# A change to a kernel

A Trainium2 kernel in raw Bass. Each change is traced through the code before it is run; then its result is given, and at the end why.

## The inputs

From the reference program:

~~~python
kernel_name = 'mk_adaln_d2_jaxref_r8_ba14d4'
~~~

The reference program's inputs, by name, type and shape:

~~~text
L0_attn_x: float32 [32, 256, 128]
L0_attn_Wq: float32 [128, 128]
L0_attn_Wk: float32 [128, 128]
L0_attn_Wv: float32 [128, 128]
L0_attn_Wo: float32 [128, 128]
L0_attn_ln_g: float32 [128]
L0_attn_ln_b: float32 [128]
L0_attn_head_scales: float32 [8]
L0_attn_head_dirs: float32 [8, 3]
L0_ffn_gate_w: bfloat16 [32, 128]
L0_ffn_bias: float32 [32]
L0_ffn_W1: bfloat16 [32, 128, 64]
L0_ffn_W3: bfloat16 [32, 128, 64]
L0_ffn_W2: bfloat16 [32, 64, 128]
L0_ffn_sw1: bfloat16 [64, 128]
L0_ffn_sw3: bfloat16 [64, 128]
L0_ffn_sw2: bfloat16 [128, 64]
L0_c: float32 [32, 128]
L0_wmod: float32 [128, 768]
L1_attn_Wk: float32 [128, 128]
L1_attn_bk: float32 [128]
L1_attn_Wq: float32 [128, 128]
L1_attn_bq: float32 [128]
L1_attn_Wv: float32 [128, 128]
L1_attn_bv: float32 [128]
L1_attn_Wbeta: float32 [16, 128]
L1_attn_bbeta: float32 [16]
L1_attn_conv_k: float32 [128, 4]
L1_attn_conv_q: float32 [128, 4]
L1_attn_conv_v: float32 [128, 4]
L1_attn_rms_w: float32 [8]
L1_attn_Wout: float32 [128, 128]
L1_attn_bout: float32 [128]
L1_ffn_norm_scale: float32 [128]
L1_ffn_w_router: float32 [8, 128]
L1_ffn_w_up: float32 [8, 704, 128]
L1_ffn_w_down: float32 [8, 128, 352]
L1_c: float32 [32, 128]
L1_wmod: float32 [128, 768]
~~~

## The kernel

This version passes the check below. Parts that the changes do not touch are left out, as marked.

~~~python
from contextlib import ExitStack
import numpy as np
import concourse.bass as bass
from concourse import mybir
F32 = mybir.dt.float32
BF16 = mybir.dt.bfloat16
U32 = mybir.dt.uint32
ALU = mybir.AluOpType
ACT = mybir.ActivationFunctionType
AX = mybir.AxisListType
B, T, D = 32, 256, 128
N = B * T
LN_EPS = 1e-5
RMS_EPS = 1e-6
CH = 512
# ... lines 16 to 26 left out
E1, HID, K1 = 8, 352, 2
# ... lines 28 to 56 left out
    at = 128 * np.arange(T // 128)[None, :] + p[:, None] + 1.0
# ... lines 58 to 75 left out
    at, out = 0, {}
# ... lines 77 to 93 left out
    def sems(self, names, tag=""):
        made = {n: self.nc.alloc_semaphore(f"{self.name}_{n}{tag}") for n in names.split()}
        self.taken += made.values()
        return Named(made)
# ... lines 98 to 160 left out
RC = CH // SLOT
class Rstd:
    STEPS = 7
# ... lines 164 to 182 left out
def load_phase(nc, dram, g):
    SIDE = PAR * TILES
    LAST = NCH // PAR - 1
    ROOT = Rstd.STEPS
    with Scope(nc, "load") as s:
        rows = s.sb("rows", [128, 4, PAR, TILES, D])
        unit = s.sb("unit", [128, PAR, TILES, D])
# ... lines 190 to 197 left out
        shift = s.sb("shift", [128, 2, 2 * SIDE])
# ... lines 199 to 207 left out
        both = range(PAR)
# ... lines 209 to 269 left out
        def _(act):
# ... lines 271 to 282 left out
            def norm2(i):
                run = i + 1
                act.wait_ge(c.shift, run + 1)
                for par in both:
# ... lines 287 to 289 left out
                    for r in range(TILES):
                        j = SIDE + par * TILES + r
                        last = nc.scalar.activation(unit2[:, par, r, :], token[par][:, 128 * r:128 * r + 128], ACT.Identity,
                                                    scale=y[:, run % 2, j:j + 1], bias=shift[:, run % 2, j:j + 1])
                    last.then_inc(k[par].unit2, 1)
            def affine(i):
                for par in both:
                    act.wait_ge(k[par].by_channel2, i + 1)
                    nc.scalar.activation(g.xnT[:, cols(i, par)], channel2[par][:, :], ACT.Identity,
                                         scale=ln[:, 0:1], bias=ln[:, 1:2]).then_inc(k[par].xn, 1)
# ... lines 300 to 308 left out
        def _(dve):
# ... lines 310 to 321 left out
            def roots(run, first, done):
                some = slice(first, 2 * SIDE)
                dve.wait_ge(c.stats, done)
                if run > 0:
                    dve.wait_ge(c.shift, run)
                for j in range(first, 2 * SIDE):
                    last = nc.vector.bn_aggr(moments[:, j, :], stats[:, j, :])
                last.then_inc(c.moments, 1)
                dve.wait_ge(c.moments, run + 1)
                nc.vector.tensor_scalar(v[:, some], moments[:, some, 1], LN_EPS, None, ALU.add).then_inc(c.v, 1)
                dve.wait_ge(c.v, run + 1)
                if run > 1:
                    for par in both:
                        dve.wait_ge(k[par].unit, min(run + 1, LAST + 1))
                        dve.wait_ge(k[par].unit2, run - 1)
                root = y[:, run % 2, some]
                nc.vector.tensor_scalar(root.bitcast(mybir.dt.int32), v[:, some].bitcast(mybir.dt.int32),
                                        -0.5, Rstd.MAGIC, ALU.mult, ALU.add).then_inc(c.guess, 1)
                dve.wait_ge(c.guess, run + 1)
                refine_roots(nc, dve, root, t[:, some], v[:, some], c.newton, ROOT * run)
                dve.wait_ge(c.newton, ROOT * (run + 1))
                nc.vector.scalar_tensor_tensor(shift[:, run % 2, some], moments[:, some, 0], -1.0, root, ALU.mult, ALU.mult)\
                    .then_inc(c.shift, 1)
# ... lines 345 to 386 left out
def attention_phase(nc, dram, g):
    with Scope(nc, "attn") as s:
# ... lines 389 to 513 left out
        def _(act):
            act.wait_ge(k.cleared, 2)
            def geo_exps(b, par, gr):
# ... lines 517 to 519 left out
                for n in range(1, KB):
                    nc.scalar.activation(p_geo[:, gr, EARLY_OFF[n]:EARLY_OFF[n + 1]],
                                         kp_wide[:, par, gr, 0:n, :].rearrange("p n i -> p (n i)"), ACT.Exp,
                                         scale=geo_cols[:, par, 0, n, gr:gr + 1], bias=geo_cols[:, par, 1, n, gr:gr + 1])
# ... lines 524 to 749 left out
class Chain:
    def __init__(self, eng, sem, per, it):
        self.eng, self.sem, self.per, self.it, self.n = eng, sem, per, it, 0
    def __call__(self, ins, wait=True):
# ... lines 754 to 758 left out
    def done(self):
        self.eng.wait_ge(self.sem, self.per * self.it + self.n)
TILES = CH // 128
ROW = D + E0
def route_phase(nc, dram, g):
    SIDE = PAR * TILES
    CHOICES = SIDE * K0
    LAST = NCH // PAR - 1
# ... lines 767 to 769 left out
    with Scope(nc, "route") as s:
        gate_w = s.sb("gate_w", [128, E0], BF16)
        gate_wf = s.sb("gate_wf", [128, E0])
        bias = s.sb("bias", [128, E0])
        iota = s.sb("iota", [128, CAP], BF16)
        before = s.sb("before", [128, 128], BF16)
# ... lines 776 to 779 left out
        unit = s.sb("unit", [128, PAR * CH])
        turned_var = s.sb("turned_var", [128, PAR * RC, SLOT])
        root_v = s.sb("root_v", [128, PAR * RC])
        root_y = s.sb("root_y", [128, PAR * RC])
        root_t = s.sb("root_t", [128, PAR * RC])
        inv = s.sb("inv", [128, PAR * CH])
        rows = s.sb("rows", [128, 2, SIDE, ROW])
# ... lines 787 to 805 left out
        mid = s.ps("mid", (128, PAR * CH))
# ... lines 807 to 813 left out
        STEPS = 2 * SIDE + 11
        MASKED = 2 * SIDE + 5
        ROOT = Rstd.STEPS
# ... lines 817 to 840 left out
        def _(pe):
# ... lines 842 to 863 left out
            def count(i):
# ... lines 865 to 901 left out
        def _(act):
# ... lines 903 to 906 left out
            def modulate(i):
                act.wait_ge(c.unit, i + 1)
                for j in range(PAR * BPC):
                    b = i * (PAR * BPC) + j
                    last = nc.scalar.activation(g.xnT[:, bass.ds(b * T, T)], unit[:, j * T:(j + 1) * T], ACT.Identity,
                                                scale=g.mod[:, 0, 4, bass.ds(b, 1)], bias=g.mod[:, 0, 3, bass.ds(b, 1)])
# ... lines 913 to 924 left out
            def weigh(i):
                at = i % 2
# ... lines 927 to 974 left out
            nc.vector.tensor_copy(before[:, :], g.t("before")).then_inc(c.consts, 1)
# ... lines 976 to 1073 left out
def experts_phase(nc, dram, g):
    LAST = E0 // PAR - 1
    AHEAD = 8
    with Scope(nc, "exp") as s:
# ... lines 1078 to 1085 left out
        rows = s.sb("rows", [128, E0 * ROW])
# ... lines 1087 to 1126 left out
        def _(pe):
# ... lines 1128 to 1134 left out
            def make_up(i):
# ... lines 1136 to 1138 left out
                for half in range(2):
                    for par in range(PAR):
                        at = (half * PAR + par) * 128
# ... lines 1142 to 1233 left out
def project_phase(nc, dram, g):
    LEAD = CONV - 1
    HEADS = H1
    SUMS = PAR * TILES * HEADS
    ROOT = Rstd.STEPS
    SIDE = PAR * TILES
    RING = 4
    with Scope(nc, "proj") as s:
# ... lines 1242 to 1244 left out
        bias = s.sb("bias", [128, 4])
        taps = s.sb("taps", [128, 3, CONV])
        last_bias = s.sb("last_bias", [128, 3])
        rows = s.sb("rows", [128, PAR, 2, TILES, D])
# ... lines 1249 to 1251 left out
        root_y = s.sb("root_y", [128, SIDE + 2 * SUMS])
        root_t = s.sb("root_t", [128, SIDE + 2 * SUMS])
        shift = s.sb("shift", [128, PAR * TILES])
        unit = s.sb("unit", [128, PAR, TILES, D])
# ... lines 1256 to 1266 left out
        sums = s.ps("sums", (128, 512))
# ... lines 1268 to 1274 left out
        LAST = NCH // PAR - 1
        cols = lambda i, par: bass.ds(i * (PAR * CH) + par * CH, CH)
        both = range(PAR)
# ... lines 1278 to 1409 left out
        def _(act):
            act.wait_ge(c.wide, 2)
            act.wait_ge(c.zeroed, 1)
            def norm(i):
                act.wait_ge(c.shift, i + 1)
                for par in both:
# ... lines 1416 to 1418 left out
                    for r in range(TILES):
                        j = par * TILES + r
                        last = nc.scalar.activation(unit[:, par, r, :], front[par][:, 128 * r:128 * r + 128], ACT.Identity,
                                                    scale=root_y[:, j:j + 1], bias=shift[:, j:j + 1])
                    last.then_inc(k[par].unit, 1)
            def modulate(i):
                for par in both:
# ... lines 1426 to 1428 left out
                    for j in range(BPC):
                        b = i * (PAR * BPC) + par * BPC + j
                        last = nc.scalar.activation(h3[:, par, j * T:(j + 1) * T], front[par][:, j * T:(j + 1) * T],
                                                    ACT.Identity, scale=g.mod[:, 1, 1, bass.ds(b, 1)],
                                                    bias=g.mod[:, 1, 0, bass.ds(b, 1)])
                    last.then_inc(k[par].modulated, 1)
            def pads(i, n):
                for par in both:
# ... lines 1437 to 1446 left out
                    nc.scalar.activation(kept[n][:, cols(i, par)], result[:, :], ACT.Identity, scale=taps[:, n, LEAD:CONV],
                                         bias=last_bias[:, n:n + 1])\
# ... lines 1449 to 1478 left out
            def tap_values(i):
                for tap in range(LEAD):
                    for par in both:
# ... lines 1482 to 1485 left out
                        nc.scalar.activation(tapped[:, use % RING], pad[:, par, 2, :, tap:tap + T], ACT.Copy,
                                             scale=taps[:, 2, tap:tap + 1]).then_inc(c.tapped, 1)
# ... lines 1488 to 1508 left out
        def _(dve):
# ... lines 1510 to 1535 left out
            def roots(run, norm, lengths):
                some = slice(0 if norm is not None else SIDE, SIDE + 2 * SUMS if lengths is not None else SIDE)
                if norm is not None:
                    dve.wait_ge(c.moments, norm + 1)
                    nc.vector.tensor_scalar(root_v[:, 0:SIDE], moments[:, :, 1], LN_EPS, None, ALU.add).then_inc(c.norm_v, 1)
                    dve.wait_ge(c.norm_v, norm + 1)
                if lengths is not None:
                    for par in both:
                        dve.wait_ge(k[par].sums0, lengths + 1)
                        dve.wait_ge(k[par].sums1, lengths + 1)
                    if lengths > 0:
                        dve.wait_ge(c.length, 3 * lengths)
                    nc.vector.tensor_scalar(root_v[:, SIDE:], sums[:, 0:2 * SUMS], 1e-30, None, ALU.max).then_inc(c.own, 1)
                    dve.wait_ge(c.own, lengths + 1)
                nc.vector.tensor_scalar(root_y[:, some].bitcast(mybir.dt.int32), root_v[:, some].bitcast(mybir.dt.int32),
                                        -0.5, Rstd.MAGIC, ALU.mult, ALU.add).then_inc(c.guess, 1)
                dve.wait_ge(c.guess, run + 1)
                refine_roots(nc, dve, root_y[:, some], root_t[:, some], root_v[:, some], c.newton, ROOT * run)
                dve.wait_ge(c.newton, ROOT * (run + 1))
                if norm is not None:
                    nc.vector.scalar_tensor_tensor(shift[:, :], moments[:, :, 0], -1.0, root_y[:, 0:SIDE], ALU.mult, ALU.mult)\
                        .then_inc(c.shift, 1)
            def convolve(i, n):
                for tap in range(LEAD):
                    for par in both:
                        done = (k[par].conv0, k[par].conv1)[n]
                        if tap == 0:
                            dve.wait_ge((k[par].padded0, k[par].padded1)[n], i + 1)
                        else:
                            dve.wait_ge(done, LEAD * i + tap)
                        out = kept[n][:, cols(i, par)].rearrange("p (b t) -> p b t", t=T)
                        nc.vector.scalar_tensor_tensor(out, pad[:, par, n, :, tap:tap + T], taps[:, n, tap:tap + 1], out,
                                                       ALU.mult, ALU.add).then_inc(done, 1)
            def invert(i):
# ... lines 1570 to 1572 left out
                nc.vector.tensor_tensor(flat, root_v[:, SIDE:], root_y[:, SIDE:], ALU.mult).then_inc(c.length, 1)
# ... lines 1574 to 1579 left out
                nc.vector.tensor_tensor(queries, queries, g.t("inv_weight_t")[:, None, :]
                                        .to_broadcast([128, HEADS * PAR * BPC, T // 128]), ALU.mult).then_inc(c.inv_made, 1)
            def scale(i, n, par):
# ... lines 1583 to 1609 left out
        def _(pool):
            def sum_rows(i):
                for par in both:
                    pool.wait_ge(k[par].rows_in, 32 * (i + 1))
                    nc.gpsimd.tensor_tensor(rows[:, par, 0], rows[:, par, 0], rows[:, par, 1], ALU.add).then_inc(k[par].summed, 1)
# ... lines 1615 to 1636 left out
            def values(i):
                for par in both:
                    pool.wait_ge(k[par].sig, i + 1)
                    v = g.vT[:, cols(i, par)]
                    nc.gpsimd.tensor_tensor(v, sig[:, par, :], v, ALU.mult).then_inc(k[par].v_part, 1)
                for par in both:
                    pool.wait_ge(k[par].v_part, i + 1)
                    pool.wait_ge(k[par].rate, i + 1)
                    v = g.vT[:, cols(i, par)]
                    nc.gpsimd.tensor_tensor(v, v, rate[:, i % 2, par, :], ALU.mult).then_inc(k[par].v_done, 1)
# ... lines 1647 to 1655 left out
def delta_phase(nc, dram, g):
# ... lines 1657 to 1661 left out
    QUAD = 4
# ... lines 1663 to 1668 left out
    with Scope(nc, "delta") as s:
        W = s.sb("W", [128, RING, DH1, B])
        sW = s.sb("sW", [128, RING, COLS])
        A = s.sb("A", [128, 8, COLS])
# ... lines 1673 to 1679 left out
        k = s.sems("zeroed product overlap cut less pairs_ready b_in v_in scaled A m3 out_made evac")
        by_half = [s.sems("m1 u m2 W", h) for h in range(2)]
# ... lines 1682 to 1707 left out
        def _(pe):
# ... lines 1709 to 1715 left out
            def values(i, pp, h):
                group = 2 * i + pp // 4
                if pp % 4 == 0 and h == 0:
                    pe.wait_ge(k.v_in, group + 1)
                moving = v_own[:, group % AHEAD, :, 2 * (pp % 4):2 * (pp % 4) + 2, some(h)].rearrange("p d t b -> p t d b")
                nc.tensor.matmul(corrections(h, pp % 2), g.t("same_head"), moving, start=True, stop=False)
# ... lines 1722 to 1753 left out
        def _(act):
            def rates(i, group):
# ... lines 1756 to 1759 left out
                nc.scalar.activation(b_ps[group % 2][:, 0:GT * B].rearrange("p (t b) -> p t b", b=B),
                                     by_token(g.bT, first, GT), ACT.Copy).then_inc(k.b_in, 1)
            def own_values(group, d):
# ... lines 1763 to 1765 left out
                ins = nc.scalar.activation(v_own[:, group % AHEAD, d], by_token(g.vT, GT * group, GT), ACT.Copy,
                                           scale=g.t("less_own")[:, d:d + 1])
                if d == DH1 - 1:
                    ins.then_inc(k.v_in, 1)
            def scale(step):
# ... lines 1771 to 1773 left out
                nc.scalar.activation(sW[:, step % RING, :], W[:, step % RING].rearrange("p d b -> p (d b)"), ACT.Copy,
                                     scale=g.t("step")[:, bass.ds(step, 1)]).then_inc(k.scaled, 1)
# ... lines 1776 to 1807 left out
        def _(dve):
# ... lines 1809 to 1832 left out
            def change(i, pp, h):
                pair = 8 * i + pp
                dve.wait_ge(by_half[h].u, pair + 1)
                key = by_token(g.kT, 2 * pair, 2)[:, :, None, some(h)].to_broadcast([128, 2, DH1, HALF])
# ... lines 1837 to 1869 left out
        def _(pool):
# ... lines 1871 to 1877 left out
            def body(i):
                for t in range(BODY):
# ... lines 1880 to 1886 left out
                    if t % QUAD == QUAD - 1:
# ... lines 1888 to 1892 left out
                        sums = A[:, first:first + QUAD].rearrange("p t (d b) -> p t d b", d=DH1)
                        query = by_token(g.qT, step - (QUAD - 1), QUAD)[:, :, None, :].to_broadcast([128, QUAD, DH1, B])
                        nc.gpsimd.tensor_tensor(m3[:, t // QUAD % 2], sums, query, ALU.mult).then_inc(k.m3, 1)
            bodies(pool, body)
def mix_phase(nc, dram, g):
    I32 = mybir.dt.int32
    HEADS = H1
    SIDE = PAR * TILES
    ROOT = Rstd.STEPS
    RMS, NORM, HEAD = slice(0, SIDE), slice(SIDE, 2 * SIDE), slice(2 * SIDE, 2 * SIDE + SIDE * HEADS)
    ROUTE = 17
    MASKED = 14
# ... lines 1905 to 1910 stand in the diff
        per_channel = s.sb("per_channel", [128, 3])
        sq = s.sb("sq", [128, 2, PAR, CH])
# ... lines 1913 to 1915 left out
        root_y = s.sb("root_y", [128, 2, HEAD.stop])
        root_t = s.sb("root_t", [128, HEAD.stop])
        shift = s.sb("shift", [128, 2, SIDE])
# ... lines 1919 to 1921 left out
        mixed = s.sb("mixed", [128, PAR, CH])
        unit = s.sb("unit", [128, PAR, TILES, D])
        h4 = s.sb("h4", [128, PAR, CH])
        rows = s.sb("rows", [128, 2, PAR, TILES, K1, ROW1])
        ids = s.sb("ids", [128, N // 128, K1], U32)
        slot = s.sb("slot", [128, N // 128 * K1], U32)
# ... lines 1928 to 1937 left out
        before = s.sb("before", [128, 128], BF16)
# ... lines 1939 to 1941 left out
        best = s.sb("best", [128, SIDE, K1])
# ... lines 1943 to 1945 left out
        onehot = s.sb("onehot", [128, SIDE, K1, E1])
        mask = s.sb("mask", [128, SIDE + 1, E1], BF16)
        less = s.sb("less", [128, SIDE, E1 + K1])
        ex = s.sb("ex", [128, SIDE, E1 + K1])
        total = s.sb("total", [128, SIDE])
        place = s.sb("place", [128, SIDE, E1])
        own = s.sb("own", [128, SIDE, K1, E1])
        place_of = s.sb("place_of", [128, SIDE, K1])
        base = s.sb("base", [128, E1])
        mid = [s.ps(f"mid{par}") for par in range(PAR)]
        front = [s.ps(f"front{par}") for par in range(PAR)]
        rowt = [s.ps(f"rowt{par}") for par in range(PAR)]
        small = s.ps("small")
        sums = s.ps("sums")
        head_sums, narrow_ps, row_sums = sums[:, 0:128], sums[:, 128:256], sums[:, 256:256 + SIDE]
        logits, counts = small[:, 0:SIDE * E1], small[:, SIDE * E1:(2 * SIDE + 1) * E1]
        c = s.sems("w_in w_ready x_first x_rest up_in up_scaled down_in consts picks region filled spare_in fills_in table ids_made"
                   " heads heads_read row_sums sums_read norm_v guess newton shift stats moments narrow narrow_out"
# ... lines 1964 to 1970 stand in the diff
        @block.sync
        def _(sp):
            for dst, name in ((w_out[:, :], "w1_out"), (router[:, :], "router"), (per_channel[:, :], "cols1")):
                sp.dma_start(dst, dram[name]).then_inc(c.w_in, 16)
            sp.dma_start(g.keptT[:, 0:PAR * CH], g.x_kept[:, 0:PAR * CH]).then_inc(c.x_first, 16)
# ... lines 1976 to 1989 left out
        def _(pe):
            pe.wait_ge(c.w_ready, 2)
            pe.wait_ge(c.consts, 5)
# ... lines 1993 to 2000 stand in the diff
                        first = par * TILES + r
                        last = nc.tensor.matmul(head_sums[:, first:first + 128 - SIDE + 1:SIDE], sq[:, 0, par, 128 * r:128 * r + 128],
                                                g.t("same_head")[:, 0:128:DH1], start=True, stop=True)
                last.then_inc(c.heads, 1)
            def narrow(i):
                pe.wait_ge(c.newton, ROOT * (i + 1))
                if i > 0:
                    pe.wait_ge(c.narrow_out, i)
                nc.tensor.transpose(narrow_ps, root_y[:, i % 2, HEAD], g.t("ident")).then_inc(c.narrow, 1)
            def widen(i):
                pe.wait_ge(c.narrow_out, i + 1)
                for par in both:
                    if i > 0:
                        pe.wait_ge(k[par].mixed, i)
                    for r in range(TILES):
                        last = nc.tensor.matmul(mid[par][:, 128 * r:128 * r + 128], pick[:, par * TILES + r, :], inv_t[:, :],
                                                start=True, stop=True)
                    last.then_inc(k[par].wide, 1)
            def project_out(i, par):
                pe.wait_ge(k[par].on, i + 1)
                nc.tensor.matmul(mid[par][:, :], w_out[:, :], on[:, par, :], start=True, stop=True).then_inc(k[par].out_made, 1)
# ... lines 2022 to 2030 left out
            def channels(i, par):
                pe.wait_ge(k[par].unit, i + 1)
                for r in range(TILES):
                    last = nc.tensor.transpose(front[par][:, 128 * r:128 * r + 128], unit[:, par, r, :], g.t("ident"))
                last.then_inc(k[par].by_channel, 1)
            def router_and_rows(i):
                if i > 0:
                    pe.wait_ge(c.counted, i)
                for par in both:
                    pe.wait_ge(k[par].modulated, i + 1)
                    if i > 0:
                        pe.wait_ge(k[par].rows_read, i)
# ... lines 2043 to 2048 left out
            def sum_rows(i):
                if i > 0:
                    pe.wait_ge(c.sums_read, i)
                for par in both:
                    pe.wait_ge(k[par].sq2, i + 1)
                    for r in range(TILES):
                        j = par * TILES + r
                        last = nc.tensor.matmul(row_sums[:, j:j + 1], sq[:, 1, par, 128 * r:128 * r + 128],
                                                g.t("ones")[:, 0:1], start=True, stop=True)
                last.then_inc(c.row_sums, 1)
            def count(i):
# ... lines 2060 to 2065 left out
                nc.tensor.matmul(counts, before[:, :], flat, start=True, stop=False)
                for d in range(1, SIDE + 1):
                    last = nc.tensor.matmul(counts[:, d * E1:WIDTH], ones[:, :], flat[:, 0:WIDTH - d * E1],
# ... lines 2069 to 2089 stand in the diff
                    back(b + 1)
                if 0 <= b <= LAST:
                    sum_rows(b)
# ... lines 2093 to 2099 stand in the diff
                for par in both:
                    nc.scalar.activation(sq[:, 0, par, :], g.vT[:, cols(i, par)], ACT.Square).then_inc(k[par].sq0, 1)
            def narrow(i):
# ... lines 2103 to 2106 left out
                nc.scalar.activation(inv_t[:, :], narrow_ps, ACT.Copy).then_inc(c.narrow_out, 1)
            def norm(i):
                act.wait_ge(c.shift, i + 1)
                for par in both:
                    act.wait_ge(k[par].by_token, i + 1)
                    if i > 0:
                        act.wait_ge(k[par].by_channel, i)
# ... lines 2114 to 2121 stand in the diff
                if i > 0:
                    act.wait_ge(k[par].x_added, i)
                nc.scalar.activation(mixed[:, par, :], mid[par][:, :], ACT.Identity, bias=per_channel[:, 1:2])\
                    .then_inc(k[par].mixed, 1)
            def modulate(i, par):
# ... lines 2127 to 2130 left out
                for j in range(BPC):
                    b = i * (PAR * BPC) + par * BPC + j
                    last = nc.scalar.activation(h4[:, par, j * T:(j + 1) * T], front[par][:, j * T:(j + 1) * T],
                                                ACT.Identity, scale=g.mod[:, 1, 4, bass.ds(b, 1)],
                                                bias=g.mod[:, 1, 3, bass.ds(b, 1)])
                last.then_inc(k[par].modulated, 1)
            def square(i):
                if i > 0:
                    act.wait_ge(c.row_sums, i)
                for par in both:
                    act.wait_ge(k[par].modulated, i + 1)
# ... lines 2142 to 2148 stand in the diff
                        act.wait_ge(done, 16 * SIDE * K1 // 2 * (i - 1))
                for r in range(TILES):
# ... lines 2151 to 2157 stand in the diff
                nc.scalar.activation(ex[:, :, :], less[:, :, :], ACT.Exp).then_inc(c.exp, 1)
            def scale_up(n):
                if n == 0:
                    act.wait_ge(c.up_in, 16)
                some = g.w_up[:, n * (2 * E1 // PIECES):(n + 1) * (2 * E1 // PIECES), :]
# ... lines 2163 to 2168 stand in the diff
                if 0 <= b <= LAST:
                    norm(b)
# ... lines 2171 to 2179 left out
                if b >= 1:
                    copy_rows(b - 1, 1)
# ... lines 2182 to 2189 stand in the diff
            nc.vector.tensor_scalar(w_out[:, :], w_out[:, :], per_channel[:, 0:1], None, ALU.mult).then_inc(c.w_ready, 1)
            nc.vector.tensor_scalar(router[:, :], router[:, :], per_channel[:, 2:3], None, ALU.mult).then_inc(c.w_ready, 1)
            nc.vector.tensor_copy(before[:, :], g.t("before")).then_inc(c.consts, 1)
# ... lines 2193 to 2198 left out
            def roots(run, heads, norm, rms):
                some = slice(RMS.start if rms is not None else NORM.start if norm is not None else HEAD.start,
                             HEAD.stop if heads is not None else NORM.stop if norm is not None else RMS.stop)
                now = run % 2
                if run > 0:
                    dve.wait_ge(c.newton, ROOT * run)
                if rms is not None:
                    dve.wait_ge(c.row_sums, rms + 1)
                    nc.vector.tensor_scalar(root_v[:, RMS], row_sums, 1.0 / D, RMS_EPS, ALU.mult, ALU.add).then_inc(c.sums_read, 1)
                    dve.wait_ge(c.sums_read, rms + 1)
                if norm is not None:
                    dve.wait_ge(c.moments, norm + 1)
                    nc.vector.tensor_scalar(root_v[:, NORM], moments[:, :, 1], LN_EPS, None, ALU.add).then_inc(c.norm_v, 1)
                    dve.wait_ge(c.norm_v, norm + 1)
                if heads is not None:
                    dve.wait_ge(c.heads, heads + 1)
                    nc.vector.tensor_scalar(root_v[:, HEAD], head_sums, 1.0 / DH1, RMS_EPS, ALU.mult, ALU.add)\
                        .then_inc(c.heads_read, 1)
                    dve.wait_ge(c.heads_read, heads + 1)
# ... lines 2218 to 2227 stand in the diff
                dve.wait_ge(c.guess, run + 1)
                refine_roots(nc, dve, y, root_t[:, some], root_v[:, some], c.newton, ROOT * run)
                dve.wait_ge(c.newton, ROOT * (run + 1))
                if norm is not None:
                    nc.vector.scalar_tensor_tensor(shift[:, now, :], moments[:, :, 0], -1.0, root_y[:, now, NORM], ALU.mult, ALU.mult)\
                        .then_inc(c.shift, 1)
            def scale_heads(i):
                for par in both:
                    dve.wait_ge(k[par].wide, i + 1)
                    if i > 0:
                        dve.wait_ge(k[par].out_made, i)
                    nc.vector.tensor_tensor(on[:, par, :], mid[par][:, :], g.vT[:, cols(i, par)], ALU.mult).then_inc(k[par].on, 1)
            def add_mixed(i):
                dve.wait_ge(c.x_first if i == 0 else c.x_rest, 16)
                for par in both:
                    dve.wait_ge(k[par].mixed, i + 1)
                    for j in range(BPC):
                        b = i * (PAR * BPC) + par * BPC + j
                        x = g.keptT[:, bass.ds(b * T, T)]
                        last = nc.vector.scalar_tensor_tensor(x, mixed[:, par, j * T:(j + 1) * T],
                                                              g.mod[:, 1, 2, bass.ds(b, 1)], x, ALU.mult, ALU.add)
                    last.then_inc(k[par].x_added, 1)
# ... lines 2250 to 2269 left out
            def choose(i):
                then = Chain(dve, c.route, ROUTE, i)
# ... lines 2272 to 2278 stand in the diff
                    then(nc.vector.tensor_tensor(tied[:, :, :], scores[:, :, :], best[:, :, n:n + 1].to_broadcast([128, SIDE, E1]),
                                                 ALU.is_equal))
                    then(nc.vector.tensor_tensor(tied[:, :, :], tied[:, :, :], from_end[:, None, :].to_broadcast([128, SIDE, E1]),
                                                 ALU.mult))
                    if n == 0:
                        if i > 0:
                            dve.wait_ge(c.exp, i)
                        then(nc.vector.tensor_tensor(less[:, :, 0:E1], scores[:, :, :], best[:, :, 0:1].to_broadcast([128, SIDE, E1]),
                                                     ALU.subtract), wait=False)
                    then(nc.vector.tensor_reduce(first[:, :], tied[:, :, :], AX.X, ALU.max))
                    then(nc.vector.tensor_tensor(onehot[:, :, n, :], tied[:, :, :], first[:, :, None].to_broadcast([128, SIDE, E1]),
# ... lines 2290 to 2293 left out
                then(nc.vector.tensor_tensor(less[:, :, E1:E1 + K1], best[:, :, :], best[:, :, 0:1].to_broadcast([128, SIDE, K1]),
# ... lines 2295 to 2297 left out
                with nc.allow_low_precision(reason="sums of one-hot rows are 0 or 1"):
                    then(nc.vector.tensor_tensor(mask[:, 0:SIDE, :], onehot[:, :, 0, :], onehot[:, :, 1, :], ALU.add), wait=False)
                return then
            def rank(i):
# ... lines 2302 to 2304 left out
                nc.vector.tensor_tensor(place[:, :, :], counts[:, 0:SIDE * E1].rearrange("p (j e) -> p j e", e=E1),
                                        base[:, None, :].to_broadcast([128, SIDE, E1]), ALU.add).then_inc(c.placed, 1)
                dve.wait_ge(c.placed, i + 1)
                nc.vector.tensor_tensor(base[:, :], base[:, :], counts[:, SIDE * E1:(SIDE + 1) * E1], ALU.add).then_inc(c.counted, 1)
                nc.vector.tensor_tensor(own[:, :, :, :], onehot[:, :, :, :], place[:, :, None, :].to_broadcast([128, SIDE, K1, E1]),
# ... lines 2310 to 2314 left out
            def share(i, then):
# ... lines 2316 to 2318 left out
                then(nc.vector.tensor_tensor(g.gate1[:, tiles(i), :], ex[:, :, E1:E1 + K1], total[:, :, None].to_broadcast([128, SIDE, K1]),
                                             ALU.mult))
            def tile_table():
# ... lines 2322 to 2330 left out
                table(nc.vector.tensor_tensor(past[:, :, :], g.t("iota")[:, :, None].to_broadcast([128, TILES1, E1]),
                                              ends[:, None, :].to_broadcast([128, TILES1, E1]), ALU.is_ge))
                table(nc.vector.tensor_reduce(of_tile[:, :], past[:, :, :], AX.X, ALU.add))
                table(nc.vector.tensor_scalar(g.tile_expert[:, :], of_tile[:, :], E1 - 1.0, None, ALU.min), wait=False)
# ... lines 2335 to 2351 stand in the diff
                    statistics(b + 1)
                if 0 <= b <= LAST:
                    skip(b)
        @block.gpsimd
        def _(pool):
# ... lines 2357 to 2360 left out
            nc.gpsimd.memset(rows[:, :, :, :, :, D + 1:ROW1].rearrange("p a b j n w -> p (a b j n) w"), 0.0).then_inc(c.ids_made, 1)
# ... lines 2362 to 2364 left out
                .then_inc(c.ids_made, 1)
            pool.wait_ge(c.filled, 1)
# ... lines 2367 to 2377 stand in the diff
                nc.gpsimd.tensor_copy(slot[:, first * K1:(first + SIDE) * K1], place_of[:, :, :].rearrange("p j c -> p (j c)"))\
                    .then_inc(c.slots, 1)
                pool.wait_ge(c.named, i + 1)
                pool.wait_ge(c.slots, i + 1)
                for par in both:
                    pool.wait_ge(k[par].rows_read, i + 1)
# ... lines 2384 to 2398 stand in the diff
    AHEAD = 2
    BEHIND = 2
    WIDE = P * 128
    with Scope(nc, "ffn") as s:
# ... lines 2403 to 2409 left out
        ring = [s.sems("loaded sent", n) for n in range(RING)]
        padded = s.sems("padded").padded
        k = [s.sems("w_val w_gate turned x_copied gate val sg hid down y", par) for par in range(2)]
        block = s.block()
        @block.sync
        def _(sp):
            for n in range(TILES1):
                row = nc.sync.value_load(g.tile_row[0:1, n:n + 1], min_val=0, max_val=E1 * CAP1 + (E1 - 1) * 128)
                if n >= RING:
                    sp.wait_ge(ring[n % RING].sent, 16 * (n // RING))
                sp.dma_start(xg[:, n % RING, :], g.rows1[bass.ds(row, 128), :]).then_inc(ring[n % RING].loaded, 16)
        @block.gpsimd
        def _(pool):
            for n in range(TILES1):
                pool.wait_ge(k[n % 2].y, n // 2 + 1)
                nc.gpsimd.indirect_dma_start(g.choice_rows, bass.IndirectOffsetOnAxis(xg[:, n % RING, D:D + 1].bitcast(U32), 0),
                                             y[:, n % RING, :], None).then_inc(ring[n % RING].sent, 16)
            for u in range(RING):
                pool.wait_ge(ring[u].sent, 16 * ((TILES1 - 1 - u) // RING + 1))
# ... lines 2429 to 2470 left out
        def _(act):
            def copy_x(n):
# ... lines 2473 to 2476 left out
                nc.scalar.activation(xgT[:, n % 4, :], x_ps[par][:, 0:128], ACT.Copy).then_inc(k[par].x_copied, 1)
            def bring_gate(n):
# ... lines 2479 to 2481 left out
                nc.scalar.activation(w_up[:, n % 4, 1, 0:HID], g.w_up[:, bass.ds(e * 2 + 1, 1), :].rearrange("c o h -> c (o h)"),
                                     ACT.Copy).then_inc(k[n % 2].w_gate, 1)
# ... lines 2484 to 2498 left out
        def _(dve):
# ... lines 2500 to 2514 left out
            def output(n):
                par = n % 2
                dve.wait_ge(k[par].down, n // 2 + 1)
                if n >= RING:
                    dve.wait_ge(ring[n % RING].sent, 16 * (n // RING))
# ... lines 2520 to 2529 left out
def combine_phase(nc, dram, g, out):
    with Scope(nc, "comb") as s:
        rows = s.sb("rows", [128, PAR, K1, TILES, D])
        part = s.sb("part", [128, PAR, K1, TILES, D])
        mixed = s.sb("mixed", [128, PAR, TILES, D])
        y = s.sb("y", [128, PAR, CH])
        done = s.sb("done", [128, PAR, TILES, D])
        by_channel = [s.ps(f"by_channel{par}") for par in range(PAR)]
        by_row = [s.ps(f"by_row{par}") for par in range(PAR)]
        k = [s.sems("in0 in1 part0 part1 mixed turned y back copied out", par) for par in range(PAR)]
# ... lines 2540 to 2542 left out
        both = range(PAR)
        by_tile = lambda ap: ap.rearrange("(r p) c -> p r c", p=128)
        @block.sync
        def _(sp):
            for i in range(0, NCH // PAR):
                for par in both:
                    sp.wait_ge(k[par].part0, i)
                    sp.wait_ge(k[par].part1, i)
                    for c, sem in enumerate((k[par].in0, k[par].in1)):
                        sp.dma_start(rows[:, par, c], by_tile(g.choice_rows[cols(i, par, c * N), :])).then_inc(sem, 16)
        @block.tensor
        def _(pe):
            for i in range(0, NCH // PAR):
                for par in both:
                    pe.wait_ge(k[par].mixed, i + 1)
# ... lines 2558 to 2569 left out
        def _(act):
            for i in range(0, NCH // PAR):
# ... lines 2572 to 2576 left out
                for par in both:
                    act.wait_ge(k[par].copied, i + 1)
                    act.dma_start(by_tile(out_rows[cols(i, par), :]), done[:, par]).then_inc(k[par].out, 16)
# ... lines 2580 to 2582 left out
        def _(dve):
            for i in range(0, NCH // PAR):
# ... lines 2585 to 2590 left out
                for par in both:
# ... lines 2592 to 2594 left out
                    nc.vector.tensor_tensor(mixed[:, par], part[:, par, 0], part[:, par, 1], ALU.add).then_inc(k[par].mixed, 1)
# ... lines 2596 to 2648 left out
def build(nc, dram, out):
# ... lines 2650 to 2652 left out
    with ExitStack() as ctx:
# ... lines 2654 to 2661 left out
        g.mod = ctx.enter_context(nc.sbuf_tensor("mod", [128, 2, 6, B], F32))
# ... lines 2663 to 2665 left out
        g.rows = nc.dram_tensor("rows", (N + CAP, ROW), F32, kind="Internal").ap()
# ... lines 2667 to 2702 left out
~~~

## The check

Each version is built for the chip and then run in the instruction-level simulator with its race detector on. The run must end, and the outputs must be finite and agree with the reference within bounds. A version can fail by a data race, a semaphore race, a deadlock, NaN or inf, wrong values, a read of memory that it has not written, or a refusal by the build. The simulator fills memory that was never written with NaN and refuses most reads of bytes that still belong to an earlier tile.

## Change 1, to the kernel above

~~~diff
--- before.py
+++ after.py
@@ -1905,6 +1905,7 @@
     FAR = -3.0e38
     LAST = NCH // PAR - 1
     PIECES = 4
+    FLIGHT = 3
     with Scope(nc, "mix") as s:
         w_out = s.sb("w_out", [128, D])
         router = s.sb("router", [128, E1])
@@ -1964,7 +1965,7 @@
                    " logits scored route mask placed counted owned ranked exp named slots")
         k = [s.sems("sq0 wide on out_made mixed x_added by_token unit by_channel modulated sq2 turned rows_read skipped",
                     par) for par in range(PAR)]
-        sent = list(s.sems("sent_even sent_odd").values())
+        sent = list(s.sems("sent0 sent1 sent2").values())
         block = s.block()
         cols = lambda i, par: bass.ds(i * (PAR * CH) + par * CH, CH)
         both = range(PAR)
@@ -1993,8 +1994,8 @@
             def sum_heads(i):
                 if i > 0:
                     pe.wait_ge(c.heads_read, i)
-                if i > 2:
-                    pe.wait_ge(c.sums_read, i - 2)
+                if i > 3:
+                    pe.wait_ge(c.sums_read, i - 3)
                 for par in both:
                     pe.wait_ge(k[par].sq0, i + 1)
                     for r in range(TILES):
@@ -2069,21 +2070,20 @@
                                             start=False, stop=d == SIDE)
                 last.then_inc(c.mask, 1)
             sum_heads(0)
+            sum_heads(1)
             for b in range(-1, LAST + 2):
                 if b + 1 <= LAST:
                     if b == -1:
                         pe.wait_ge(c.picks, SIDE)
                     narrow(b + 1)
                     widen(b + 1)
-                if b == -1:
-                    sum_heads(1)
                 for par in both:
                     if b + 1 <= LAST:
                         project_out(b + 1, par)
                     if 0 <= b <= LAST:
                         channels(b, par)
-                if b >= 0 and b + 2 <= LAST:
-                    sum_heads(b + 2)
+                if b + 3 <= LAST:
+                    sum_heads(b + 3)
                 if b >= 1:
                     count(b - 1)
                 if b + 1 <= LAST:
@@ -2093,7 +2093,6 @@
                     router_and_rows(b)
         @block.scalar
         def _(act):
-            act.wait_ge(c.w_in, 48)
             def head_squares(i):
                 if i > 0:
                     act.wait_ge(c.heads, i)
@@ -2114,8 +2113,8 @@
                     for r in range(TILES):
                         j = par * TILES + r
                         last = nc.scalar.activation(unit[:, par, r, :], front[par][:, 128 * r:128 * r + 128], ACT.Identity,
-                                                    scale=root_y[:, (i + 1) % 2, SIDE + j:SIDE + j + 1],
-                                                    bias=shift[:, (i + 1) % 2, j:j + 1])
+                                                    scale=root_y[:, i % 2, SIDE + j:SIDE + j + 1],
+                                                    bias=shift[:, i % 2, j:j + 1])
                     last.then_inc(k[par].unit, 1)
             def add_bias(i, par):
                 act.wait_ge(k[par].out_made, i + 1)
@@ -2142,7 +2141,7 @@
                     nc.scalar.activation(sq[:, 1, par, :], h4[:, par, :], ACT.Square).then_inc(k[par].sq2, 1)
             def copy_rows(i, par):
                 if par == 0:
-                    act.wait_ge(c.newton, ROOT * (i + 3))
+                    act.wait_ge(c.newton, ROOT * (i + 4))
                 act.wait_ge(k[par].turned, i + 1)
                 if i > 1:
                     for done in sent:
@@ -2151,7 +2150,7 @@
                     j = par * TILES + r
                     last = nc.scalar.activation(rows[:, i % 2, par, r, :, 0:D],
                                                 rowt[par][:, None, 128 * r:128 * r + 128].to_broadcast([128, K1, D]),
-                                                ACT.Copy, scale=root_y[:, i % 2, j:j + 1])
+                                                ACT.Copy, scale=root_y[:, (i + 1) % 2, j:j + 1])
                 last.then_inc(k[par].rows_read, 1)
             def exps(i):
                 act.wait_ge(c.route, ROUTE * i + MASKED)
@@ -2163,6 +2162,8 @@
                 nc.scalar.activation(some, some, ACT.Copy, scale=per_channel[:, 2:3]).then_inc(c.up_scaled, 1)
             head_squares(0)
             head_squares(1)
+            head_squares(2)
+            act.wait_ge(c.w_in, 48)
             for b in range(-1, LAST + 2):
                 if b + 1 <= LAST:
                     narrow(b + 1)
@@ -2182,8 +2183,8 @@
                     exps(b - 1)
                 if 0 <= b < PIECES:
                     scale_up(b)
-                if b + 3 <= LAST:
-                    head_squares(b + 3)
+                if b + 4 <= LAST:
+                    head_squares(b + 4)
         @block.vector
         def _(dve):
             dve.wait_ge(c.w_in, 48)
@@ -2218,10 +2219,10 @@
                 if run > 1:
                     dve.wait_ge(c.narrow, min(run - 1, LAST + 1))
                     for par in both:
-                        if run > 2:
-                            dve.wait_ge(k[par].unit, min(run - 2, LAST + 1))
                         if run > 3:
-                            dve.wait_ge(k[par].rows_read, run - 3)
+                            dve.wait_ge(k[par].unit, min(run - 3, LAST + 1))
+                        if run > 4:
+                            dve.wait_ge(k[par].rows_read, run - 4)
                 y = root_y[:, now, some]
                 nc.vector.tensor_scalar(y.bitcast(I32), root_v[:, some].bitcast(I32), -0.5, Rstd.MAGIC, ALU.mult, ALU.add)\
                     .then_inc(c.guess, 1)
@@ -2272,7 +2273,7 @@
                 for par in both:
                     dve.wait_ge(k[par].turned, i + 1)
                 nc.vector.tensor_tensor(score[:, :, :], logits.rearrange("p (j e) -> p j e", e=E1),
-                                        root_y[:, i % 2, RMS][:, :, None].to_broadcast([128, SIDE, E1]), ALU.mult).then_inc(c.scored, 1)
+                                        root_y[:, (i + 1) % 2, RMS][:, :, None].to_broadcast([128, SIDE, E1]), ALU.mult).then_inc(c.scored, 1)
                 dve.wait_ge(c.scored, i + 1)
                 def first_best(scores, n):
                     then(nc.vector.tensor_reduce(best[:, :, n], scores[:, :, :], AX.X, ALU.max))
@@ -2335,17 +2336,23 @@
                 table(nc.vector.tensor_tensor(past[:, :, :], past[:, :, :], jump[:, None, :].to_broadcast([128, TILES1, E1]), ALU.mult))
                 table(nc.vector.tensor_reduce(first_row[:, :], past[:, :, :], AX.X, ALU.add))
                 table(nc.vector.scalar_tensor_tensor(g.tile_row[:, :], g.t("iota"), 128.0, first_row[:, :], ALU.mult, ALU.add))
+            def round_of_roots(b):
+                roots(b + 2, b + 2 if b + 2 <= LAST else None, b if 0 <= b <= LAST else None, b - 1 if b >= 1 else None)
+            round_of_roots(-2)
             for b in range(-1, LAST + 2):
-                roots(b + 1, b + 1 if b + 1 <= LAST else None, b if 0 <= b <= LAST else None, b - 1 if b >= 1 else None)
+                if b >= 0:
+                    round_of_roots(b)
+                if b + 1 <= LAST:
+                    scale_heads(b + 1)
+                if b == -1:
+                    round_of_roots(b)
                 then = choose(b - 1) if b >= 1 else None
                 if b + 1 <= LAST:
-                    scale_heads(b + 1)
+                    add_mixed(b + 1)
                 if b >= 1:
                     rank(b - 1)
                 if b == LAST + 1:
                     tile_table()
-                if b + 1 <= LAST:
-                    add_mixed(b + 1)
                 if b >= 1:
                     share(b - 1, then)
                 if b + 1 <= LAST:
@@ -2367,11 +2374,13 @@
             pool.wait_ge(c.ids_made, 3)
             nc.gpsimd.tensor_scalar(fill[:, :, D:D + 1].bitcast(U32), fill_id[:, :, None], float(K1 * N), None, ALU.add)\
                 .then_inc(c.filled, 1)
+            def sent_by(count, n):
+                return (count - n + FLIGHT - 1) // FLIGHT
             def send(i):
                 first = i * SIDE
                 if i > 1:
-                    for done in sent:
-                        pool.wait_ge(done, 16 * SIDE * K1 // 2 * (i - 1))
+                    for n, done in enumerate(sent):
+                        pool.wait_ge(done, 16 * sent_by((i - 1) * SIDE * K1, n))
                 nc.gpsimd.tensor_copy(rows[:, i % 2, :, :, :, D:D + 1].bitcast(U32).rearrange("p a j n w -> p (a j n) w"),
                                       ids[:, first:first + SIDE, :].rearrange("p t c -> p (t c)")[:, :, None]).then_inc(c.named, 1)
                 pool.wait_ge(c.ranked, i + 1)
@@ -2384,15 +2393,15 @@
                     for j in range(TILES):
                         for n in range(K1):
                             at = (first + par * TILES + j) * K1 + n
-                            if at > 1:
-                                pool.wait_ge(sent[at % 2], 16 * (at // 2))
+                            if at >= FLIGHT:
+                                pool.wait_ge(sent[at % FLIGHT], 16 * (at // FLIGHT))
                             nc.gpsimd.indirect_dma_start(g.rows1, bass.IndirectOffsetOnAxis(slot[:, at:at + 1], 0),
-                                                         rows[:, i % 2, par, j, n, :], None).then_inc(sent[at % 2], 16)
+                                                         rows[:, i % 2, par, j, n, :], None).then_inc(sent[at % FLIGHT], 16)
             for i in range(0, LAST + 1):
                 send(i)
             pool.wait_ge(c.up_scaled, PIECES)
-            for done in sent:
-                pool.wait_ge(done, 16 * SIDE * K1 // 2 * (LAST + 1))
+            for n, done in enumerate(sent):
+                pool.wait_ge(done, 16 * sent_by((LAST + 1) * SIDE * K1, n))
 def ffn_phase(nc, dram, g):
     P = len(HC)
     RING = 16
~~~

### Trace

1. Hunks in order:
   - Mix phase constant `FLIGHT = 3`.
   - `sent` grows from two to three semaphores.
   - `sum_heads` waits `sums_read` at `i - 3`.
   - PE order: `sum_heads(1)` before the loop, then `sum_heads(b + 3)`.
   - ACT: the `w_in` wait moves below three `head_squares` calls.
   - `norm` reads `root_y`/`shift` slot `i % 2`.
   - `copy_rows` waits `newton` at `ROOT * (i + 4)` and reads slot `(i + 1) % 2`.
   - `head_squares(b + 4)` replaces `b + 3`.
   - `roots` guards shift by one run.
   - `choose` reads slot `(i + 1) % 2`.
   - DVE: `round_of_roots`, with `scale_heads` and `add_mixed` moved earlier.
   - Pool: `sent_by`, and the `send` waits and increments now go modulo 3.

2. Run numbering. `round_of_roots(b)` is run b+2, with heads b+2, norm b and rms b-1. Norm i is run i+2, slot `i % 2`, which matches `norm`. Rms i is run i+3, slot `(i + 1) % 2`, complete at newton `ROOT * (i + 4)`, which matches `copy_rows` and `choose`. Heads i is run i, slot `i % 2`, and PE `narrow` waits `ROOT * (i + 1)`. All slots agree.

3. Is a slot overwritten too soon? Run r replaces run r-2, which held heads r-2, norm r-4 and rms r-5. The guards are `narrow` at r-1, `unit` at r-3 and `rows_read` at r-4. Each names exactly the last reader, and `choose` reads on DVE itself and waits `scored`. For r = 4: unit 1 covers norm 0. For r = 9: narrow min(8, LAST+1). Closed.

4. Startup. ACT `head_squares(0)` needs nothing of `w_in`, since it reads `g.vT`. `head_squares(1)` waits heads 1 and `head_squares(2)` waits heads 2. PE `sum_heads(1)` waits `heads_read` 1, given by `round_of_roots(-2)`, whose only head wait is heads 1. PE then does `narrow(0)` and `widen(0)`; DVE `scale_heads(0)` waits `wide` 1, then round -1 reads heads 1. PE `sum_heads(2)` waits `heads_read` 2, from round -1. No cycle. `per_channel` is first used by ACT in `add_bias`, after the moved `w_in` wait.

5. Sums bank. `head_sums`, `narrow_ps` and `row_sums` are slices of `sums`, a 512-column fp32 tile if it has the default shape: one 2 KiB bank. The Trainium skill's PSUM page states that two engines on one bank and quadrant collide even at disjoint columns. Before, `narrow(b+1)` waited on the round that had read the bank, and the next `sum_heads` came after `widen`, hence after `narrow_out`. Now `narrow(b + 1)` waits newton `ROOT * (b + 2)`, the end of round b-1, while DVE round b reads `head_sums` for b+2, filled in PE trip b-1. At b = 0: `narrow(1)` waits newton through run 1 and `narrow_out` 1, and round 0 (run 2) waits heads 3 and moments 1. No printed wait puts its `head_sums` read before or after `narrow(1)`, and run 2's narrow guard is only 1, which is `narrow(0)`. The bytes are disjoint, so this is a bank matter only.

6. How likely is the overlap in step 5 in time? `narrow(1)` follows `back(0)` on PE closely, apart from `narrow_out` already given. Round 0 comes after the statistics of trip -1, which depend on the same transposes, plus aggregation. An actual overlap in the first trip looks unlikely; in later trips it depends on timing in omitted lines. It remains a possible fault.

7. Pool semaphores. PAR is 2 here (semaphores and PSUM pairs cover two), TILES = 4, so SIDE = 8, and a send makes SIDE*K1 = 16 DMAs. N = 8192 and CH = 512 give NCH = 16 and LAST = 7. `sent_by(16, n)` is 6, 5, 5 for n = 0, 1, 2. `sent_by(128, n)` is 43, 43, 42, sum 128. Each DMA `at` waits `16 * (at // 3)` on its own semaphore, the full count of its predecessors, so one DMA is in flight per semaphore. The pool side is consistent and respects the skill's DMA warning against two in-flight DMAs sharing one semaphore.

8. Who else waits on `sent`? ACT `copy_rows`:
   `for done in sent:` followed by `act.wait_ge(done, 16 * SIDE * K1 // 2 * (i - 1))`.
   The second line is not touched by the diff: one hunk ends at `for done in sent:`, and the next starts after `for r in range(TILES):`. So each of three semaphores must reach 128*(i-1), that is 8*(i-1) DMAs, although each now receives a third of the stream.

9. By hand, with DMAs available before `copy_rows(i)` being those of sends 0..i-1, 16*i in all:
   - i = 2: needs 8 each; after 32 DMAs the counts are 11, 11, 10. Passes, and 8 each covers the 16 of send 0.
   - i = 3: needs 16 each; after 48 DMAs the counts are 16, 16, 16. Passes exactly, once send 2 has finished.
   - i = 4: needs 24 each (value 384); after 64 DMAs the counts are 22, 21, 21 (352, 336, 336). Not met.

10. Can send 4 supply the rest? `send(4)` executes `pool.wait_ge(k[par].rows_read, i + 1)`, value 5, for each parity before that parity's first indirect DMA. `rows_read` 5 comes only from `last.then_inc(k[par].rows_read, 1)` at the end of `copy_rows(4, par)`, which is stuck behind the wait of step 9. ACT waits on Pool's DMAs and Pool waits on ACT. No other printed increment touches `sent`. `copy_rows(4, ...)` is reached in trip b = 5, since LAST = 7. The cycle is closed on every schedule.

11. Could i = 3 already lock? It needs all of send 2, which needs `rows_read` 3 from `copy_rows(2)` and `ranked` 3 from `rank(2)` in DVE trip 3. `copy_rows(3)` is ACT trip 4. DVE trip 3 does not need rows 3. It only serialises.

12. Remaining places. `sum_heads(b + 3)` waits `sums_read` b, given in DVE round b after `sum_rows(b - 1)` of the earlier PE trip. `head_squares(b + 4)` waits heads b+4, from PE trip b. `add_mixed` before `rank` keeps its own waits. These close.

13. Weighing. The stale factor `// 2` in ACT `copy_rows` against three semaphores stops ACT at i = 4 for certain: 384 wanted, at most 352 or 336 reachable. The unordered sharing of the `sums` bank comes earlier in the run, and could be reported first if the detector judges banks by ordering rather than by overlap or by bytes; that is not certain. The forecast is a hang, with the bank conflict as the alternative.

Verdict before the run: it deadlocks (chance of passing: 2 in 100).

### Result

The version failed with a data race.

~~~text
PsumBankConflict: PSUM bank conflict (core 0): DVE READ(mix_sums) and the earlier PE WRITE(mix_sums) both use PSUM bank 7, partitions 0-31, and nothing orders them: the earlier instruction is PE instruction #4138 and engine DVE is only synchronized with PE instructions through #4137.
Prior Instruction I-22125 :  PE Matmult wait:S[mix_narrow_out]>=1 out=[dt.float32@mix_sums_set+128:[[512, 128], [1, 128]]] in=[dt.float32@tables_sb_set:[[2944, 128], [1, 128]], dt.float32@mix_root_y_set+160:[[288, 128], [1, 128]]] start_tensor_calc=True stop_tensor_calc=True is_transpose=True tile_size=(128, 128) tile_position=(0, 0)  update:S[mix_narrow]++1
Current Instruction I-23368 : DVE TensorScalarPtr wait:S[mix_heads]>=3 out=[dt.float32@mix_root_v_set+16:[[144, 128], [1, 128]]] in=[dt.float32@mix_sums_set:[[512, 128], [1, 128]], 0.125, 0.000001] op0=AluOpType.mult reverse0=False op1=AluOpType.add reverse1=False apply_transpose=False is_tensor_scalar_addr=False is_scalar_tensor_tensor=False is_tensor_tensor_scan=False negate_second_output=False  update:S[mix_heads_read]++1
~~~

## Trying a fix

Step 5 names this race: matmult #4138 is `narrow(1)` (`mix_narrow_out` >= 1), the DVE read is round 0 (`mix_heads` >= 3). `roots` must wait for `narrow_out` before either bank read, covering ACT's read too. Step 8's stale `// 2` in `copy_rows` needs `sent_by`.

~~~diff
--- before.py
+++ after.py
@@ -1967,4 +1967,6 @@
                     par) for par in range(PAR)]
         sent = list(s.sems("sent0 sent1 sent2").values())
+        def sent_by(count, n):
+            return (count - n + FLIGHT - 1) // FLIGHT
         block = s.block()
         cols = lambda i, par: bass.ds(i * (PAR * CH) + par * CH, CH)
@@ -2145,6 +2147,6 @@
                 act.wait_ge(k[par].turned, i + 1)
                 if i > 1:
-                    for done in sent:
-                        act.wait_ge(done, 16 * SIDE * K1 // 2 * (i - 1))
+                    for n, done in enumerate(sent):
+                        act.wait_ge(done, 16 * sent_by((i - 1) * SIDE * K1, n))
                 for r in range(TILES):
                     j = par * TILES + r
@@ -2204,4 +2206,6 @@
                 if run > 0:
                     dve.wait_ge(c.newton, ROOT * run)
+                if run > 0:
+                    dve.wait_ge(c.narrow_out, min(run, LAST + 1))
                 if rms is not None:
                     dve.wait_ge(c.row_sums, rms + 1)
@@ -2375,6 +2379,4 @@
             nc.gpsimd.tensor_scalar(fill[:, :, D:D + 1].bitcast(U32), fill_id[:, :, None], float(K1 * N), None, ALU.add)\
                 .then_inc(c.filled, 1)
-            def sent_by(count, n):
-                return (count - n + FLIGHT - 1) // FLIGHT
             def send(i):
                 first = i * SIDE
~~~

Run b+2 now reads `sums` only after `narrow(b + 1)` and its ACT copy, which need only round b-1, so no cycle forms. Later PE writes already follow that round's reads. At i = 4 ACT now asks for 16 DMAs each, which sends 0 to 2 supply. The remaining risk is an ordering in left-out lines of ACT or `statistics` that the earlier stop hid; it seems small. Chance of passing: 84 in 100.

The patched version passed the check.

The patched version passed, though it was not run on a chip. The new wait cures the race and keeps the change. It gives up overlap: from run 2 on, a round's bank reads and its norm part stand behind ACT's copy. For run 1 `wide` already covers it. "need only round b-1" is too narrow. PE's `narrow(b + 1)` also waits for the preceding `narrow_out`, and it stands in PE order behind `router_and_rows(b - 1)`, which waits for `counted` from `rank(b - 2)`. ACT's copy stands behind the `exps` of the trip before, which wait for `choose(b - 2)`. All of these come from DVE's trip b-1 or earlier, so there is still no cycle. The `sent_by` hunk was not run alone.

## Why change 1 failed

The deciding rule comes from the message: same bank, same partitions, no ordering; disjoint columns do not help. The passing kernel issued `sum_heads(b + 2)` after `narrow(b + 1)`, so the next heads wait covered the transpose.

The Trainium skill's PSUM page says that an actual overlap raises `PSUM_COLLISION`. Nothing in the failing code excludes the overlap, but whether a chip run would hit it is not run.

The trace in hindsight. Step 5 found the exact pair and the missing order. Step 6 then weighed it by timing: "An actual overlap in the first trip looks unlikely". Step 13 left open whether the check judges banks by ordering, and ranked the conflict below the hang. The weighing went wrong by counting overlap in time. The message faults the pair because "nothing orders them", and that order is missing on every schedule. It also arises at trip 0, while the stuck `copy_rows(4, ...)` is reached only in trip 5, so it had to be met first.

Step 5's doubt about the shape of `sums` is settled by the message, whose partition step is 512 elements.

The arithmetic of steps 8 to 10 recounts correctly: 384 wanted against 352, 336 and 336. That hang was not run. The patched version does not have it, because ACT now waits `16 * sent_by((i - 1) * SIDE * K1, n)`.

To carry over. When a producer is issued further ahead in a PSUM bank that several results share, check each reader against every access by another engine to the same bank and 32-partition quadrant, reads included. Treat a pair with no ordering as a fault, and rank it by the trip in which it first appears, not by whether its times seem to overlap.
